# A change to a kernel

A Trainium2 kernel in raw Bass. Each change is traced through the code before it is run; then its result is given, and at the end why.

## The inputs

From the reference program:

~~~python
kernel_name = 'mk_xattn_ffn_d1_seqx_r8_a7a450'
~~~

The reference program's inputs, by name, type and shape:

~~~text
x: float32 [16, 128, 256]
ctx_1024: float32 [16, 128, 128]
L0_xattn_Wq: float32 [256, 2048]
L0_xattn_Wk: float32 [128, 2048]
L0_xattn_Wv: float32 [128, 2048]
L0_xattn_Wo: float32 [2048, 256]
L0_xattn_gq: float32 [128]
L0_xattn_gk: float32 [128]
L0_ffn_w_gate: float32 [1024, 256]
L0_ffn_w_up: float32 [1024, 256]
L0_ffn_w_down: float32 [256, 1024]
L0_ffn_ln_weight: float32 [1024]
~~~

## The kernel

This version passes the check below. Parts that the changes do not touch are left out, as marked.

~~~python
from contextlib import ExitStack
import concourse.bass as bass
from concourse import mybir
from concourse.alu_op_type import AluOpType as ALU
F32 = mybir.dt.float32
F16 = mybir.dt.float16
ACT = mybir.ActivationFunctionType
AX_X = mybir.AxisListType.X
P = 128
B, SQ, DM = 16, 128, 256
SKV, CD = 128, 128
H, D = 16, 128
INNER = H * D
FF = 1024
KT = DM // P
G, HG = 4, 4
GW = HG * D
NT = B * G
FJ = FF // P
ATT_EPS = 1e-5
LN_EPS = 1e-5
Q_EPS = 1e-5
RMS_EPS = 1e-6
TINY = 1e-15
ROUND = 12582912.0
TOP = 4096.0
H_SCALE = 256.0
Q_SHIFT = 2.0 ** -13
SQ_SHIFT = 2.0 ** -21
K_SCALE = 256.0
P_SCALE = 32768.0
O_SHIFT = 2.0 ** -12
AT_SSQ, AT_S, AT_X, AT_O, AT_E = 1, 3, 4, 6, 7
AT_T, AT_GU, AT_HT, AT_DN, AT_FO = 1, 2, 5, 6, 7
FFN_AT = NT + AT_O - AT_GU
F_CHUNKS = 12
FW = 3 * KT * FF // F_CHUNKS
PREP_AT = NT
LN_FIRST = (PREP_AT - AT_E - 1) // G
XB = 4
W_CHUNKS = 6
A_AT = {1: (0, 4), 2: (4, 8)}
LN_AT = {"start": (0, 2), 0: (2, 4), 3: (4, 6), 4: (6, 7), 5: (7, 8)}
LN_BANK = (0, 1, 2, 3, 0, 1, 2, 0)
SLOTS = 4
def build_program(nc, x, ctx, ctxT, wq, wk, wvT, wo, gq, gk, wgT, wuT, wdT, lnw, out):
    stack = ExitStack()
    with stack:
        def sb(name, shape, dt=F32):
            return stack.enter_context(nc.sbuf_tensor(name, shape, dt))
        def pb(name, shape, dt=F32):
            return stack.enter_context(nc.psum_tensor(name, shape, dt))
        def sem(name):
            return stack.enter_context(nc.semaphore(name))
        xs = sb("xs", [P, B, DM])
# ... lines 56 to 58 left out
        cTs = sb("cTs", [P, 2, B * SKV], F16)
        cs = sb("cs", [P, 2, B, CD], F16)
        As = sb("As", [P, 2, H, DM], F16)
        stage = sb("stage", [P, 6144])
        wq_f = stage[:, 0:KT * INNER].rearrange("p (k n) -> p k n", k=KT)
        wk_f = stage[:, KT * INNER:6144]
        raw = sb("raw", [P, 4096])
        cT_f = raw[:, 0:B * SKV]
        c_f = raw[:, B * SKV:4096].rearrange("p (b n) -> p b n", b=B)
        work = sb("work", [P, 8 * GW])
        wvo = sb("wvo", [P, 6144])
        A_f = wvo[:, H * CD:6144].rearrange("p (h n) -> p h n", h=H)
# ... lines 71 to 78 left out
        mv = sb("mv", [P, B, 2])
        rstd = sb("rstd", [P, B])
        negh = sb("negh", [P, 16])
        amax = sb("amax", [P, 4])
# ... lines 83 to 85 left out
        scl = sb("scl", [P, 4])
        amaxA = sb("amaxA", [P, 3])
        gmaxA = sb("gmaxA", [P, 2])
        sclA = sb("sclA", [P, 1])
# ... lines 90 to 112 left out
        pT = sb("pT", [P, 2, 2, GW], F16)
        hf = work[:, 0:XB * DM].rearrange("p (s n) -> p s n", s=XB)
        hf_late = wvo[:, 0:2 * XB * DM].rearrange("p (s n) -> p s n", s=2 * XB)
        def hf_of(b):
            return hf[:, b % XB, :] if b < 2 * XB else hf_late[:, b - 2 * XB, :]
        ohl = sb("ohl", [P, 2, 2, GW], F16)
        KQ = pb("KQ", [P, 2 * GW])
        SO = pb("SO", [P, 2 * GW])
        QB = KQ[:, GW:2 * GW]
        SB, OB = SO[:, 0:GW], SO[:, GW:2 * GW]
        TK = pb("TK", [P, 2 * GW], F16)
        EB = pb("EB", [P, 512])
        TM = pb("TM", [P, 2 * GW])
        TPf, MB = TM[:, 0:GW], TM[:, GW:2 * GW]
        TKf = TK[:, :].bitcast(F32)
        KB = (KQ[:, 0:GW], TKf)
# ... lines 129 to 132 left out
        wk_in = sem("wk_in")
        cT_in = sem("cT_in")
# ... lines 135 to 137 left out
        ffn_in = sem("ffn_in")
# ... lines 139 to 142 left out
        rstd_ok = sem("rstd_ok")
# ... lines 144 to 146 left out
        gmax_ps = sem("gmax_ps")
        scales_ok = sem("scales_ok")
        h_ok = sem("h_ok")
        hT_ps = sem("hT_ps")
        hhi_ok = sem("hhi_ok")
        hlo_ok = sem("hlo_ok")
        w_hi = sem("w_hi")
        w_lo = sem("w_lo")
        c_hi = sem("c_hi")
        c_lo = sem("c_lo")
        A_ps = sem("A_ps")
        A_cp = sem("A_cp")
# ... lines 159 to 163 left out
        A_hi = sem("A_hi")
        A_lo = sem("A_lo")
# ... lines 166 to 193 left out
        absum = sb("absum", [P, 3])
# ... lines 195 to 213 left out
        def slots(ap, n):
            return ap.rearrange("p (s n) -> p s n", s=n)
# ... lines 216 to 221 left out
        wsum_ok = sem("wsum_ok")
# ... lines 223 to 258 left out
        def straight(step, lo, hi):
            for s in range(lo, hi):
                step(s // G, s % G)
# ... lines 262 to 275 left out
        def live(b, g, off, n=NT):
            return not isinstance(b, int) or 0 <= G * b + g - off < n
        def now(b, g):
            return G * b + g if isinstance(b, int) else -1
        def batch(b, g, off):
            return b + (g - off) // G
        def need(eng, s, b, g, off, back=0):
            k = g - off + 1 - back
            if isinstance(b, int):
                if G * b + k > 0:
                    eng.wait_ge(s, G * b + k)
            else:
                eng.wait_ge(s, b * G + k)
        def need_dma(eng, s, b, g, off, back=0):
            k = g - off - back
            if isinstance(b, int):
                if G * b + k >= 0:
                    eng.wait_ge(s, 16 * ((G * b + k) // 2 + 1))
            else:
                eng.wait_ge(s, b * (8 * G) + 16 * (k // 2 + 1))
        def pairs(matmul, out, left, right, start, stop):
            for n, (i, j) in enumerate(((0, 0), (0, 1), (1, 0))):
                last = matmul(out, lhsT=left(i), rhs=right(j), start=start and n == 0, stop=stop and n == 2)
            return last
        def heads(ap):
            return ap.rearrange("p (h n) -> p h n", h=HG)
        def spread(ap, n):
            return ap.rearrange("p (h a) -> p h a", a=1).to_broadcast([P, HG, n])
        def part(n, c):
            return lambda i: (wks[:, i, c] if n == "k" else wqs[:, i, :, c])
        def group_cols(g):
            return slice(g * GW, (g + 1) * GW)
        splits = [(lambda i: cTs[:, i, 0:512], cT_f[:, 0:512], 1)]
        for g in range(G):
            splits.append((part("k", group_cols(g)), wk_f[:, group_cols(g)], 2))
            splits.append((part("q", group_cols(g)), wq_f[:, :, group_cols(g)], 0))
        def c_cols(g):
            return lambda i: cTs[:, i, group_cols(g)]
        for g in range(1, G):
            splits.append((c_cols(g), cT_f[:, group_cols(g)], 1))
        SPLIT_AT = {"start": (0, 5), 0: (5, 7), 1: (7, 9), 4: (9, 10), 5: (10, 11), 6: (11, 12)}
        W_SPLIT, CT_SPLIT = 9, 12
        ln_parts = (slice(0, LN_FIRST), slice(LN_FIRST, B))
        @block.sync
        def _(sp):
            def x_load(i):
                c = slice(XB * i, XB * i + XB)
                sp.dma_start(xs[:, c, :], x[c].rearrange("b p n -> p b n")).then_inc(x_in[i], 16)
            x_load(0)
            sp.dma_start(wk_f, wk).then_inc(wk_in, 16)
            sp.dma_start(wq_f[:, 1, :], wq[P:2 * P]).then_inc(wq_in[1], 16)
            x_load(1)
            sp.dma_start(wo_f, wo.rearrange("(h d) n -> d h n", d=D)).then_inc(wvo_in, 16)
            sp.dma_start(c_f, ctx.rearrange("b p n -> p b n")).then_inc(c_in, 16)
            x_load(2)
            x_load(3)
            for t in range(NT + 4):
                if t == 3:
                    sp.wait_ge(w_lo, W_SPLIT)
                    for c, n, w in ((0, KT, wgT), (2048, KT, wuT), (4096, FJ, wdT)):
                        sp.dma_start(stage[:, c:c + 2048].rearrange("p (k n) -> p k n", k=n),
                                     w.rearrange("(k p) n -> p k n", p=P)).then_inc(ffn_in, 16)
                if t == 12:
                    sp.wait_ge(w_lo, CT_SPLIT)
                    sp.wait_ge(c_lo, B // XB)
                    sp.dma_start(lnr, lnw.to_broadcast([P, FF])).then_inc(lnr_in, 16)
                if t >= 4:
                    k = t - 4
                    sp.wait_ge(plo_ok, k + 1)
                    if k >= 2:
                        sp.wait_ge(o_ps, k - 1)
                    sp.dma_start_transpose(pT[:, k % 2, :, :].rearrange("p a (h n) -> p (a h) n", h=HG),
                                           phl[:, k % 2, :, :].rearrange("p a n -> p (a n)")).then_inc(pT_in[k % 2], 16)
                if 1 <= t <= NT:
                    k = t - 1
                    sp.wait_ge(klo_ok, k + 1)
                    if k >= 2:
                        sp.wait_ge(s_ps, k - 1)
                    sp.dma_start_transpose(kT[:, k % 2, :, :].rearrange("p a (h n) -> p (a h) n", h=HG),
                                           khl[:, k % 2, :, :].rearrange("p a n -> p (a n)")).then_inc(kT_in[k % 2], 16)
            for t in range(B):
                sp.wait_ge(f_out, t + 1)
                sp.dma_start(out[t], fo[:, t % 2, :]).then_inc(stored[t % 2], 16)
            for i in range(2):
                sp.wait_ge(stored[i], 16 * B // 2)
        @block.gpsimd
        def _(pool):
# ... lines 363 to 374 left out
            pool.wait_ge(consts, 8)
            def roots(lo, hi):
                pool.wait_ge(stats, hi)
                c = slice(XB * lo, XB * hi)
                pool.tensor_tensor(rstd[:, c], rstd[:, c], negh[:, c], ALU.pow).then_inc(rstd_ok, 1)
            roots(0, 1)
            roots(1, 2)
            def c_low(i):
                c = slice(XB * i, XB * i + XB)
                pool.wait_ge(c_hi, i + 1)
                pool.tensor_tensor(cs[:, 1, c, :], c_f[:, c, :], cs[:, 0, c, :], ALU.subtract).then_inc(c_lo, 1)
            def ffn_roots(i):
                c = ln_parts[i]
                pool.wait_ge(f_va, i + 1)
                pool.tensor_tensor(fvar[:, c], fvar[:, c], negh[:, c], ALU.pow).then_inc(f_rs, 1)
            def step(b, g):
                if live(b, g, AT_X):
                    s = (g - AT_X) % 2
                    need(pool, rinv_ok, b, g, AT_X)
                    need_dma(pool, pT_in[s], b, g, AT_X, 2)
                    pool.tensor_tensor(heads(phl[:, s, 0, :]), heads(pe[:, s, :]), spread(rinv[:, s, :], SKV),
                                       ALU.mult).then_inc(phi_ok, 1)
                if live(b, g, 0):
                    s = g % 2
                    need(pool, qsq_ok, b, g, 0)
                    need(pool, ssq_ps, b, g, 0, 2)
                    pool.tensor_tensor(qshl[:, s, 1, :], qsq[:, s, :], qshl[:, s, 0, :],
                                       ALU.subtract).then_inc(qslo_ok, 1)
                if live(b, g, 0, NT + 1):
                    if live(b, g, 0):
                        need(pool, kse_ok, b, g, 0)
                    need(pool, qse_ok, b, g, 1)
                    need(pool, klo_ok, b, g, 0, 4)
                    need(pool, exp_ok, b, g, 0, 5)
                    pool.tensor_tensor(rkq[:, g % 4, :], kqe[:, g % 2, :], negh[:, 0:2 * HG],
                                       ALU.pow).then_inc(root_ok, 1)
                if now(b, g) in range(1, 1 + B // XB):
                    c_low(g - 1 if b == 0 else 3)
                if now(b, g) == 2:
                    roots(2, B // XB)
                if now(b, g) == PREP_AT:
                    ffn_roots(0)
            def ffn(b, g):
                if now(b, g) == 3:
                    pool.wait_ge(lnr_in, 16)
                    pool.wait_ge(wc_ok, F_CHUNKS)
                if now(b, g) == G:
                    ffn_roots(1)
                if live(b, g, 3, B):
                    s, r = (g - 3) % 2, (g - 3) % SLOTS
                    need(pool, f_hh, b, g, 3)
                    need(pool, f_hr, b, g, 3, 2)
                    pool.tensor_tensor(hw[:, s, :], hh[:, s, :], lnr, ALU.mult).then_inc(f_hw, 1)
                    need(pool, f_va2, b, g, 3)
                    need(pool, f_s2, b, g, 3, 4)
                    pool.tensor_tensor(hrr[:, r, :], hva[:, r, :], negh[:, 0:1],
                                       ALU.pow).then_inc(f_rr, 1)
            steps(pool, step, ffn)
        @block.scalar
        def _(act):
            act.dma_start(cT_f, ctxT).then_inc(cT_in, 16)
            act.dma_start(gqk[:, 0:1], gq).then_inc(g_in, 16)
            act.dma_start(gqk[:, 1:2], gk).then_inc(g_in, 16)
            act.dma_start(wq_f[:, 0, :], wq[0:P]).then_inc(wq_in[0], 16)
            act.dma_start(wvT_f, wvT.rearrange("(h d) c -> d h c", d=D)).then_inc(wvo_in, 16)
            def copy_scaled(o, i, s):
                return act.activation(o, i, ACT.Copy, scale=s)
            def ln_high(at):
                for i in range(*LN_AT.get(at, (0, 0))):
                    act.wait_ge(hT_ps, i + 1)
                    act.copy(hT[:, 0, :, 2 * i * SQ:(2 * i + 2) * SQ],
                             LN_banks[LN_BANK[i]].rearrange("p (k n) -> p k n", k=KT)).then_inc(hhi_ok, 1)
            ln_high("start")
            act.wait_ge(scales_ok, 1)
            def split(at):
                for dst, src, n in splits[slice(*SPLIT_AT.get(at, (0, 0)))]:
                    copy_scaled(dst(0), src, scl[:, n:n + 1]).then_inc(w_hi, 1)
            split("start")
            def c_high(i):
                c = slice(XB * i, XB * i + XB)
                act.wait_ge(c_in, 16)
                copy_scaled(cs[:, 0, c, :], c_f[:, c, :], scl[:, 1:2])
                copy_scaled(c_f[:, c, :], c_f[:, c, :], scl[:, 1:2]).then_inc(c_hi, 1)
            def A_out(at):
                for i in range(*A_AT.get(at, (0, 0))):
                    act.wait_ge(A_ps, i + 1)
                    act.copy(A_f[:, 2 * i:2 * i + 2, :],
                             A_banks[i % 4].rearrange("p (h n) -> p h n", h=2)).then_inc(A_cp, 1)
            def step(b, g):
                ln_high(now(b, g) - 1 if now(b, g) > 0 else None)
                if live(b, g, AT_X):
                    s = (g - AT_X) % 2
                    need(act, nb_ok, b, g, AT_X)
                    need(act, plo_ok, b, g, AT_X, 2)
                    for h in range(HG):
                        c = slice(h * SKV, (h + 1) * SKV)
                        ins = act.activation(pe[:, s, c], SB[:, c], ACT.Exp,
                                             scale=rkq[:, (g - AT_X + 1) % 4, HG + h:HG + h + 1],
                                             bias=nbias[:, s, h:h + 1], accum_out=psm[:, s, h:h + 1])
                    ins.then_inc(exp_ok, 1)
                if live(b, g, 0):
                    s = g % 2
                    need(act, q_ps, b, g, 0)
                    need(act, ssq_ps, b, g, 0, 2)
                    act.activation(qshl[:, s, 0, :], QB, ACT.Square, scale=SQ_SHIFT)
                    need(act, qslo_ok, b, g, 0, 2)
                    act.activation(qsq[:, s, :], QB, ACT.Square, scale=SQ_SHIFT).then_inc(qsq_ok, 1)
                    need(act, s_ps, b, g, 0, 4)
                    copy_scaled(qhl[:, g, 0, :], QB, gcol[:, 0:1]).then_inc(qhi_ok, 1)
                split(now(b, g))
                if not isinstance(b, int) and g == 0:
                    c = bass.ds((b - 2) * FW, FW)
                    act.wait_ge(wscl_ok, 1)
                    act.activation(stage[:, c], stage[:, c], ACT.Identity,
                                   scale=winv[:, bass.ds(b - 2, 1)], bias=roundc[:, 0:1]).then_inc(wr_ok, 1)
                if live(b, g, AT_O):
                    s = (g - AT_O) % 2
                    need(act, o_ps, b, g, AT_O)
                    need(act, e_ps, b, g, AT_O, 2)
                    act.activation(ohl[:, s, 0, :], OB, ACT.Copy, scale=O_SHIFT).then_inc(ohi_ok, 1)
                if live(b, g, 0):
                    s = g % 2
                    need(act, k_ps, b, g, 0)
                    need(act, kse_ok, b, g, 0, 2)
                    need(act, ksq_ok, b, g, 0, 1)
                    for h in range(HG):
                        c = slice(h * D, (h + 1) * D)
                        ins = act.activation(kjunk[:, c], KB[s][:, c], ACT.Square, accum_out=kss[:, s, h:h + 1])
                    ins.then_inc(ksq_ok, 1)
                A_out(now(b, g))
                if now(b, g) in range(B // XB):
                    c_high(g)
                if now(b, g) in range(3, 7):
                    act.wait_ge(Ascl_ok, 1)
                    hg = slice((4 * b + g - 3) * HG, (4 * b + g - 2) * HG)
                    copy_scaled(As[:, 0, hg, :], A_f[:, hg, :], sclA[:, 0:1]).then_inc(A_hi, 1)
            def ffn(b, g):
                if now(b, g) == 0:
                    act.wait_ge(f_nm, 1)
                    act.wait_ge(q_ps, NT)
                if now(b, g) == 2 * G - 1:
                    act.wait_ge(f_nm, 2)
                if live(b, g, 0, B):
                    s, t = g % 2, b * G + g
                    need(act, f_xr, b, g, 0, 2)
                    act.activation(fx[:, s, :], xs[:, t, :], ACT.Identity, scale=fvar[:, bass.ds(t, 1)],
                                   bias=fnm[:, bass.ds(t, 1)]).then_inc(f_fx, 1)
                if live(b, g, AT_HT + 1, B):
                    s = (g - AT_HT - 1) % 2
                    need(act, f_hT_ps, b, g, AT_HT + 1)
                    need(act, f_y, b, g, AT_HT + 1, 2)
                    act.activation(hqT[:, s, :, :], TM[:, :].rearrange("p (j n) -> p j n", j=FJ), ACT.Identity,
                                   bias=nroundc[:, 0:1]).then_inc(f_hT, 1)
                if live(b, g, 1, B):
                    s, r = (g - 1) % 2, (g - 1) % SLOTS
                    need(act, f_sx, b, g, 1)
                    need(act, f_xT_ps, b, g, 1, 2)
                    act.activation(fxr[:, s, :], fx[:, s, :], ACT.Identity, scale=xsc[:, r, :],
                                   bias=roundc[:, 0:1]).then_inc(f_xr, 1)
                if live(b, g, 3, B):
                    s, r = (g - 3) % 2, (g - 3) % SLOTS
                    need(act, f_hh, b, g, 3)
                    need(act, f_va2, b, g, 3, 4)
                    act.activation(hjunk[:, s, :], hh[:, s, :], ACT.Square,
                                   accum_out=hss[:, r, :]).then_inc(f_sq, 1)
                if live(b, g, AT_GU, B):
                    r = (g - AT_GU) % SLOTS
                    need(act, f_gu, b, g, AT_GU)
                    need(act, f_hh, b, g, AT_GU, 1)
                    act.activation(sil, KQ[:, :], ACT.Silu, scale=xcg[:, r, 0:1]).then_inc(f_sil, 1)
                if live(b, g, AT_T, B):
                    s = (g - AT_T) % 2
                    need(act, f_xT_ps, b, g, AT_T)
                    need(act, f_gu, b, g, AT_T, 2)
                    act.activation(fxT[:, s, :, :], TKf[:, 0:2 * P].rearrange("p (k n) -> p k n", k=KT),
                                   ACT.Identity, bias=nroundc[:, 0:1]).then_inc(f_xT, 1)
            steps(act, step, ffn)
        @block.vector
        def _(dve):
            count = [0]
            def link(ins):
                count[0] += 1
                ins.then_inc(chain, 1)
                dve.wait_ge(chain, count[0])
            def statistics(i):
                c = slice(XB * i, XB * i + XB)
                dve.wait_ge(x_in[i], 16)
                for b in range(c.start, c.stop):
                    ins = dve.bn_stats(st6[:, b, :], xs[:, b, :])
                link(ins)
                for b in range(c.start, c.stop):
                    ins = dve.bn_aggr(mv[:, b, :], st6[:, b, :])
                link(ins)
                dve.tensor_scalar(rstd[:, c], mv[:, c, 1], LN_EPS, H_SCALE ** -2, ALU.add,
                                  ALU.mult).then_inc(stats, 1)
            def layernorm(lo, hi):
                for b in range(lo, hi):
                    dve.wait_ge(rstd_ok, min(b // XB, 2) + 1)
                    if b in (XB, XB + 2):
                        dve.wait_ge(hT_ps, (b - XB) // 2 + 1)
                    if b == 2 * XB:
                        dve.wait_ge(A_ps, H // 2)
                    dve.tensor_scalar(hf_of(b), xs[:, b, :], mv[:, b, 0:1], rstd[:, b:b + 1],
                                      ALU.subtract, ALU.mult).then_inc(h_ok, 1)
            def amax_of(n, src):
                return dve.tensor_reduce(amax[:, n:n + 1], src, axis=AX_X, op=ALU.max, apply_absolute_value=True)
            statistics(0)
            dve.wait_ge(cT_in, 16)
            amax_of(1, cT_f)
            layernorm(0, XB)
            dve.wait_ge(wk_in, 16)
            amax_of(2, wk_f)
            dve.wait_ge(g_in, 32)
            link(dve.tensor_tensor(gg[:, :], gqk[:, 0:1], gqk[:, 1:2], ALU.mult))
            amax_of(3, gg[:, :])
            for k in range(KT):
                dve.wait_ge(wq_in[k], 16)
                ins = dve.tensor_reduce(wmax[:, k:k + 1], wq_f[:, k, :], axis=AX_X, op=ALU.max,
                                        apply_absolute_value=True)
            link(ins)
            dve.tensor_reduce(amax[:, 0:1], wmax[:, :], axis=AX_X, op=ALU.max).then_inc(amax_ok, 1)
            def ln_low(at):
                for i in range(*LN_AT.get(at, (0, 0))):
                    dve.wait_ge(hhi_ok, i + 1)
                    c = slice(2 * i * SQ, (2 * i + 2) * SQ)
                    dve.tensor_tensor(hT[:, 1, :, c], LN_banks[LN_BANK[i]].rearrange("p (k n) -> p k n", k=KT),
                                      hT[:, 0, :, c], ALU.subtract).then_inc(hlo_ok, 1)
            ln_low("start")
            dve.wait_ge(gT_ps, 1)
            link(dve.tensor_reduce(gmax[0:4, :], MB[0:4, P:2 * P], axis=AX_X, op=ALU.max))
            dve.tensor_scalar(gdiag[0:4, :], ident_f[0:4, 0:4], gmax[0:4, 0:1], None, ALU.mult).then_inc(gdiag_ok, 1)
            dve.wait_ge(gmax_ps, 1)
            link(dve.tensor_scalar(tmp[:, 0:4], MB[:, 4:8], TINY, None, ALU.max))
            link(dve.reciprocal(tmp[:, 4:8], tmp[:, 0:4]))
            link(dve.tensor_scalar(scl[:, :], tmp[:, 4:8], TOP, None, ALU.mult))
# ... lines 610 to 612 left out
            link(dve.tensor_scalar(epsk[:, :], epsk[:, :], epsk[:, :], D * Q_EPS, ALU.mult, ALU.mult))
            dve.tensor_scalar(gcol[:, :], gg[:, :], tmp[:, 7:8], Q_SHIFT, ALU.mult, ALU.mult).then_inc(scales_ok, 1)
            def split(at):
                lo, hi = SPLIT_AT.get(at, (0, 0))
                for i in range(lo, hi):
                    dst, src, n = splits[i]
                    dve.wait_ge(w_hi, i + 1)
                    dve.scalar_tensor_tensor(out=dst(1), in0=src, scalar=scl[:, n:n + 1], in1=dst(0),
                                             op0=ALU.mult, op1=ALU.subtract).then_inc(w_lo, 1)
            split("start")
            statistics(1)
            def A_max(n):
                dve.wait_ge(A_cp, 4 * n + 4)
                ins = dve.tensor_reduce(amaxA[:, n:n + 1], wvo[:, H * CD + 2048 * n:H * CD + 2048 * n + 2048],
                                        axis=AX_X, op=ALU.max, apply_absolute_value=True)
                if n == 1:
                    link(ins)
                    dve.tensor_reduce(amaxA[:, 2:3], amaxA[:, 0:2], axis=AX_X, op=ALU.max).then_inc(Amax_ok, 1)
            def variances(c):
                dve.wait_ge(f_st, c.stop)
                for t in range(c.start, c.stop):
                    ins = dve.bn_aggr(mv[:, t, :], st6[:, t, :])
                link(ins)
                dve.tensor_scalar(fvar[:, c], mv[:, c, 1], LN_EPS, None, ALU.add).then_inc(f_va, 1)
            def step(b, g):
                if now(b, g) == 0:
                    layernorm(XB, 2 * XB)
                if live(b, g, AT_X):
                    s = (g - AT_X) % 2
                    need(dve, exp_ok, b, g, AT_X)
                    need(dve, phi_ok, b, g, AT_X, 2)
                    dve.tensor_scalar(pss[:, s, :], psm[:, s, :], 1.0 / P_SCALE, None, ALU.mult).then_inc(pss_ok, 1)
                if live(b, g, AT_SSQ):
                    need(dve, ssq_ps, b, g, AT_SSQ)
                    need(dve, root_ok, b, g, AT_SSQ, 1)
                    dve.tensor_scalar(kqe[:, g % 2, HG:2 * HG], MB[:, 0:HG], epsq[:, 0:1], mulq[:, 0:1],
                                      ALU.add, ALU.mult).then_inc(qse_ok, 1)
                if live(b, g, AT_X):
                    s = (g - AT_X) % 2
                    need(dve, pss_ok, b, g, AT_X)
                    dve.reciprocal(rinv[:, s, :], pss[:, s, :]).then_inc(rinv_ok, 1)
                ln_low(now(b, g) - 1 if now(b, g) > 0 else None)
                if now(b, g) in (1, 2):
                    statistics(now(b, g) + 1)
                if now(b, g) == 3:
                    layernorm(2 * XB, 3 * XB)
                if now(b, g) in range(4, 8):
                    dve.wait_ge(A_hi, g + 1)
                    hg = slice(g * HG, (g + 1) * HG)
                    dve.scalar_tensor_tensor(out=As[:, 1, hg, :], in0=A_f[:, hg, :], scalar=sclA[:, 0:1],
                                             in1=As[:, 0, hg, :], op0=ALU.mult, op1=ALU.subtract).then_inc(A_lo, 1)
                if now(b, g) in (5, 6, 7):
                    dve.wait_ge(ffn_in, 48)
                    dve.tensor_reduce(absum[:, g - 1:g], stage[:, (g - 1) * 2048:g * 2048], axis=AX_X,
                                      op=ALU.add, apply_absolute_value=True).then_inc(wsum_ok, 1)
                if live(b, g, AT_S):
                    s = (g - AT_S) % 2
                    need(dve, s_ps, b, g, AT_S)
                    dve.tensor_reduce(smax[:, s, :], heads(SB), axis=AX_X, op=ALU.max).then_inc(smax_ok, 1)
                if live(b, g, 0):
                    s = g % 2
                    need(dve, qhi_ok, b, g, 0)
                    dve.scalar_tensor_tensor(out=qhl[:, g, 1, :], in0=QB, scalar=gcol[:, 0:1],
                                             in1=qhl[:, g, 0, :], op0=ALU.mult,
                                             op1=ALU.subtract).then_inc(qlo_ok, 1)
                if live(b, g, AT_S):
                    s, r = (g - AT_S) % 2, (g - AT_S + 1) % 4
# ... lines 680 to 714 left out
                if live(b, g, 0):
# ... lines 716 to 718 left out
                    dve.tensor_scalar(kqe[:, s, 0:HG], kss[:, s, :], epsk[:, 0:1], 2.0 ** -23,
                                      ALU.add, ALU.mult).then_inc(kse_ok, 1)
                if live(b, g, 1):
                    s, r = (g - 1) % 2, (g - 1) % 4
# ... lines 723 to 729 left out
                if (g - AT_E) % G == G - 1 and live(b, g, AT_E):
                    bb = batch(b, g, AT_E)
                    need(dve, e_ps, b, g, AT_E)
                    dve.scalar_tensor_tensor(out=xs[:, bb, :], in0=EB[:, 0:DM], scalar=osc[:, 0:1],
                                             in1=xs[:, bb, :], op0=ALU.mult, op1=ALU.add).then_inc(x1_ok, 1)
                if now(b, g) == 2:
                    A_max(0)
                    A_max(1)
                if now(b, g) == 3:
                    layernorm(3 * XB, B)
                    dve.wait_ge(AT_ps, 1)
                    dve.tensor_reduce(gmaxA[0:1, 0:1], MB[0:1, P:2 * P], axis=AX_X, op=ALU.max).then_inc(AgM_ok, 1)
                    dve.wait_ge(AgM_ps, 1)
                    link(dve.tensor_scalar(gmaxA[:, 1:2], MB[:, 4:5], TINY, None, ALU.max))
# ... lines 744 to 748 left out
                if (g - AT_E - 1) % G == G - 1 and live(b, g, AT_E + 1):
                    bb = batch(b, g, AT_E + 1)
                    dve.wait_ge(x1_ok, bb + 1)
                    dve.bn_stats(st6[:, bb, :], xs[:, bb, :]).then_inc(f_st, 1)
                if now(b, g) == 7:
                    dve.wait_ge(wgs_ok, 1)
                    dve.wait_ge(c_lo, B // XB)
                    link(dve.tensor_scalar(wmean[:, :], MB[:, 8:11], 1.0 / (DM * FF), 1e-5, ALU.mult, ALU.max))
                    n = F_CHUNKS // 3
# ... lines 758 to 762 left out
            def center(i):
                c = ln_parts[i]
                dve.wait_ge(f_rs, i + 1)
                dve.scalar_tensor_tensor(out=fnm[:, c], in0=mv[:, c, 0], scalar=-1.0, in1=fvar[:, c],
                                         op0=ALU.mult, op1=ALU.mult).then_inc(f_nm, 1)
            def ffn(b, g):
# ... lines 769 to 828 left out
                if live(b, g, 4, B):
# ... lines 830 to 832 left out
                    dve.tensor_scalar(hr[:, s, :], hw[:, s, :], hfa[:, r, :], ROUND, ALU.mult,
                                      ALU.add).then_inc(f_hr, 1)
                if live(b, g, AT_GU, B):
                    s, r = (g - AT_GU) % 2, (g - AT_GU) % SLOTS
# ... lines 837 to 843 left out
        def _(te):
            def wvo_product(i):
                for j in range(2):
                    ins = te.matmul(A_banks[i % 4][:, j * DM:(j + 1) * DM], lhsT=wvT_f[:, 2 * i + j, :],
                                    rhs=wo_f[:, 2 * i + j, :], start=True, stop=True)
                ins.then_inc(A_ps, 1)
            te.wait_ge(consts, 8)
            def ln_transposes(at):
                for i in range(*LN_AT.get(at, (0, 0))):
                    te.wait_ge(h_ok, 2 * i + 2)
                    bank = LN_banks[LN_BANK[i]]
                    if i == 7:
                        te.wait_ge(hlo_ok, 5)
                    for k in range(KT):
                        for j in range(2):
                            c = (2 * k + j) * P
                            ins = te.transpose(bank[:, c:c + P], hf_of(2 * i + j)[:, k * P:(k + 1) * P], ident_f[:, :])
                    ins.then_inc(hT_ps, 1)
            ln_transposes("start")
            te.wait_ge(amax_ok, 1)
            te.transpose(MB[0:4, P:2 * P], amax[:, :], ident_f[:, :]).then_inc(gT_ps, 1)
            te.wait_ge(gdiag_ok, 1)
            te.matmul(MB[:, 4:8], lhsT=ones_f[0:4, :], rhs=gdiag[0:4, :], start=True, stop=True).then_inc(gmax_ps, 1)
            te.wait_ge(scales_ok, 1)
            te.wait_ge(hlo_ok, 2)
            def step(b, g):
                if live(b, g, 0):
                    if now(b, g) in range(G):
                        te.wait_ge(w_lo, 3 + 2 * g)
                    if now(b, g) == 2 * G - 1:
                        te.wait_ge(w_lo, CT_SPLIT)
                        te.wait_ge(hlo_ok, B // 2)
                    tok = bass.ds(b * SKV, SKV)
                    need(te, qlo_ok, b, g, 0, 1)
                    for h in range(HG):
# ... lines 879 to 883 left out
                if live(b, g, AT_O):
                    s, bb = (g - AT_O) % 2, batch(b, g, AT_O)
                    if now(b, g) == AT_O:
                        te.wait_ge(c_lo, 1)
                        te.wait_ge(hlo_ok, 7)
                    if now(b, g) == 2 * G - 1:
                        te.wait_ge(c_lo, B // XB)
                    need_dma(te, pT_in[s], b, g, AT_O)
                    need(te, olo_ok, b, g, AT_O, 1)
                    pairs(te.matmul, OB, lambda i: cs[:, i, bb, :], lambda j: pT[:, s, j, :],
                          True, True).then_inc(o_ps, 1)
                if live(b, g, AT_S):
                    s, r = (g - AT_S) % 2, (g - AT_S) % 4
# ... lines 897 to 919 left out
                if live(b, g, 0):
                    tok = bass.ds(b * SKV, SKV)
                    need(te, klo_ok, b, g, 0, 2)
                    pairs(te.matmul, KB[g % 2], lambda i: cTs[:, i, tok],
                          lambda j: wks[:, j, g * GW:(g + 1) * GW], True, True).then_inc(k_ps, 1)
                if live(b, g, AT_E):
                    gi, s = (g - AT_E) % G, (g - AT_E) % 2
                    if now(b, g) in range(AT_E, AT_E + G):
                        te.wait_ge(A_lo, gi + 1)
                    if now(b, g) == AT_E:
                        te.wait_ge(hlo_ok, 6)
                    if now(b, g) != AT_E and gi == 0:
                        te.wait_ge(x1_ok, batch(b, g, AT_E))
                    need(te, olo_ok, b, g, AT_E)
# ... lines 934 to 939 left out
                if now(b, g) == 1:
                    te.wait_ge(wvo_in, 32)
                    te.wait_ge(hlo_ok, 4)
                for i in range(*A_AT.get(now(b, g), (0, 0))):
                    if i >= 4:
# ... lines 945 to 959 left out
            def ffn(b, g):
                if now(b, g) == AT_DN:
                    te.wait_ge(x1_ok, B)
                if now(b, g) == AT_T:
                    te.wait_ge(klo_ok, NT)
                if now(b, g) == AT_GU:
                    te.wait_ge(wc_ok, F_CHUNKS)
                    for s in (klo_ok, qlo_ok, exp_ok, olo_ok):
                        te.wait_ge(s, NT)
                if now(b, g) == AT_HT:
                    te.wait_ge(hlo_ok, B // 2)
                    te.wait_ge(qse_ok, NT)
                if live(b, g, AT_GU, B):
                    s = (g - AT_GU) % 2
                    need(te, f_xT, b, g, AT_GU)
                    need(te, f_hh, b, g, AT_GU, 1)
                    for banks, w in ((KQ, wgq), (SO, wuq)):
                        for i in range(2):
                            for k in range(KT):
                                ins = te.matmul(banks[:, i * 512:(i + 1) * 512], lhsT=fxT[:, s, k, :],
                                                rhs=w[:, k, i * 512:(i + 1) * 512],
                                                start=k == 0, stop=k == KT - 1)
                    ins.then_inc(f_gu, 1)
                if live(b, g, AT_HT, B):
                    s = (g - AT_HT) % 2
                    need(te, f_hr, b, g, AT_HT)
                    need(te, f_hT, b, g, AT_HT, 1)
                    for j in range(FJ):
                        ins = te.transpose(TM[:, j * P:(j + 1) * P], hr[:, s, j * P:(j + 1) * P], ident_f[:, :])
                    ins.then_inc(f_hT_ps, 1)
                if live(b, g, AT_T, B):
                    s = (g - AT_T) % 2
                    need(te, f_xr, b, g, AT_T)
                    need(te, f_xT, b, g, AT_T, 1)
                    for k in range(KT):
                        ins = te.transpose(TKf[:, k * P:(k + 1) * P], fxr[:, s, k * P:(k + 1) * P], ident_f[:, :])
                    ins.then_inc(f_xT_ps, 1)
                if live(b, g, AT_DN, B):
                    s = (g - AT_DN) % 2
                    need(te, f_hT, b, g, AT_DN)
                    need(te, f_out, b, g, AT_DN, 1)
                    for j in range(FJ):
                        ins = te.matmul(EB[:, 0:DM], lhsT=hqT[:, s, j, :], rhs=wdq[:, j, :],
                                        start=j == 0, stop=j == FJ - 1)
                    ins.then_inc(f_y, 1)
            steps(te, step, ffn)
_OUT = (B, SQ, DM)
def kernel(x, ctx_1024, L0_xattn_Wq, L0_xattn_Wk, L0_xattn_Wv, L0_xattn_Wo, L0_xattn_gq, L0_xattn_gk,
# ... lines 1008 to 1029 left out
    args = [nc.dram_tensor(k, v.shape, mybir.dt.from_np(v.dtype), kind="ExternalInput").ap()
            for k, v in arrays.items()]
    args.append(nc.dram_tensor("out_0", _OUT, F32, kind="ExternalOutput").ap())
# ... lines 1033 to 1036 left out
~~~

## The check

Each version is built for the chip and then run in the instruction-level simulator with its race detector on. The run must end, and the outputs must be finite and agree with the reference within bounds. A version can fail by a data race, a semaphore race, a deadlock, NaN or inf, wrong values, a read of memory that it has not written, or a refusal by the build. The simulator fills memory that was never written with NaN and refuses most reads of bytes that still belong to an earlier tile.

## Change 1, to the kernel above

~~~diff
--- before.py
+++ after.py
@@ -40,8 +40,10 @@
 XB = 4
 W_CHUNKS = 6
 A_AT = {1: (0, 4), 2: (4, 8)}
-LN_AT = {"start": (0, 2), 0: (2, 4), 3: (4, 6), 4: (6, 7), 5: (7, 8)}
-LN_BANK = (0, 1, 2, 3, 0, 1, 2, 0)
+LN_AT = {"start": (0, 2), 0: (2, 4), 3: (4, 5), 4: (5, 6), 5: (6, 7), 6: (7, 8)}
+LN_POOL = {2: 8, 3: 10, 4: 12, 5: 14}
+A_HI = {4: (0, 1), 5: (1, 2), 6: (2, 4)}
+LN_BANK = (0, 1, 2, 3, 0, 1, 0, 1)
 SLOTS = 4
 def build_program(nc, x, ctx, ctxT, wq, wk, wvT, wo, gq, gk, wgT, wuT, wdT, lnw, out):
     stack = ExitStack()
@@ -113,6 +115,8 @@
         pT = sb("pT", [P, 2, 2, GW], F16)
         hf = work[:, 0:XB * DM].rearrange("p (s n) -> p s n", s=XB)
         hf_late = wvo[:, 0:2 * XB * DM].rearrange("p (s n) -> p s n", s=2 * XB)
+        junk0 = work[:, 6 * GW:8 * GW].bitcast(F16)
+        junk1 = work[:, 0:2 * GW].bitcast(F16)
         def hf_of(b):
             return hf[:, b % XB, :] if b < 2 * XB else hf_late[:, b - 2 * XB, :]
         ohl = sb("ohl", [P, 2, 2, GW], F16)
@@ -147,11 +151,15 @@
         gmax_ps = sem("gmax_ps")
         scales_ok = sem("scales_ok")
         h_ok = sem("h_ok")
+        hp_ok = sem("hp_ok")
         hT_ps = sem("hT_ps")
         hhi_ok = sem("hhi_ok")
         hlo_ok = sem("hlo_ok")
         w_hi = sem("w_hi")
         w_lo = sem("w_lo")
+        wp_sc = sem("wp_sc")
+        wp_lo = sem("wp_lo")
+        asum_ok = sem("asum_ok")
         c_hi = sem("c_hi")
         c_lo = sem("c_lo")
         A_ps = sem("A_ps")
@@ -305,16 +313,21 @@
             return lambda i: (wks[:, i, c] if n == "k" else wqs[:, i, :, c])
         def group_cols(g):
             return slice(g * GW, (g + 1) * GW)
-        splits = [(lambda i: cTs[:, i, 0:512], cT_f[:, 0:512], 1)]
-        for g in range(G):
-            splits.append((part("k", group_cols(g)), wk_f[:, group_cols(g)], 2))
-            splits.append((part("q", group_cols(g)), wq_f[:, :, group_cols(g)], 0))
         def c_cols(g):
             return lambda i: cTs[:, i, group_cols(g)]
+        def k_split(g):
+            return part("k", group_cols(g)), wk_f[:, group_cols(g)], 2
+        def q_split(g):
+            return part("q", group_cols(g)), wq_f[:, :, group_cols(g)], 0
+        splits = [q_split(0), (c_cols(0), cT_f[:, group_cols(0)], 1), k_split(0)]
+        for g in range(1, G):
+            splits += [k_split(g), q_split(g)]
         for g in range(1, G):
             splits.append((c_cols(g), cT_f[:, group_cols(g)], 1))
-        SPLIT_AT = {"start": (0, 5), 0: (5, 7), 1: (7, 9), 4: (9, 10), 5: (10, 11), 6: (11, 12)}
-        W_SPLIT, CT_SPLIT = 9, 12
+        HI_AT = {"start": (0, 5), 0: (5, 7), 1: (7, 9), 4: (9, 10), 5: (10, 11), 6: (11, 12)}
+        LO_AT = {"start": (0, 3), 4: (9, 10), 5: (10, 11), 6: (11, 12)}
+        POOL_LO_AT = {"start": (3, 5), 0: (5, 7), 1: (7, 9)}
+        W_SPLIT, WP_SPLIT, CT_SPLIT = 3, 6, 6
         ln_parts = (slice(0, LN_FIRST), slice(LN_FIRST, B))
         @block.sync
         def _(sp):
@@ -332,6 +345,7 @@
             for t in range(NT + 4):
                 if t == 3:
                     sp.wait_ge(w_lo, W_SPLIT)
+                    sp.wait_ge(wp_lo, WP_SPLIT)
                     for c, n, w in ((0, KT, wgT), (2048, KT, wuT), (4096, FJ, wdT)):
                         sp.dma_start(stage[:, c:c + 2048].rearrange("p (k n) -> p k n", k=n),
                                      w.rearrange("(k p) n -> p k n", p=P)).then_inc(ffn_in, 16)
@@ -377,7 +391,22 @@
                 pool.wait_ge(stats, hi)
                 c = slice(XB * lo, XB * hi)
                 pool.tensor_tensor(rstd[:, c], rstd[:, c], negh[:, c], ALU.pow).then_inc(rstd_ok, 1)
+            def split_low(at):
+                lo, hi = POOL_LO_AT.get(at, (0, 0))
+                for i in range(lo, hi):
+                    dst, src, n = splits[i]
+                    pool.wait_ge(w_hi, i + 1)
+                    pool.tensor_scalar(src, src, scl[:, n:n + 1], None, ALU.mult).then_inc(wp_sc, 1)
+                    pool.wait_ge(wp_sc, i - 2)
+                    pool.tensor_tensor(dst(1), src, dst(0), ALU.subtract).then_inc(wp_lo, 1)
+            def layernorm_pool(b0):
+                for b in range(b0, b0 + 2):
+                    pool.wait_ge(rstd_ok, 3)
+                    pool.wait_ge(A_ps, H // 2)
+                    pool.tensor_scalar(hf_of(b), xs[:, b, :], mv[:, b, 0:1], rstd[:, b:b + 1],
+                                       ALU.subtract, ALU.mult).then_inc(hp_ok, 1)
             roots(0, 1)
+            split_low("start")
             roots(1, 2)
             def c_low(i):
                 c = slice(XB * i, XB * i + XB)
@@ -412,6 +441,10 @@
                     c_low(g - 1 if b == 0 else 3)
                 if now(b, g) == 2:
                     roots(2, B // XB)
+                if now(b, g) in LN_POOL:
+                    layernorm_pool(LN_POOL[now(b, g)])
+                if now(b, g) >= 0:
+                    split_low(now(b, g))
                 if now(b, g) == PREP_AT:
                     ffn_roots(0)
             def ffn(b, g):
@@ -444,10 +477,14 @@
                     act.wait_ge(hT_ps, i + 1)
                     act.copy(hT[:, 0, :, 2 * i * SQ:(2 * i + 2) * SQ],
                              LN_banks[LN_BANK[i]].rearrange("p (k n) -> p k n", k=KT)).then_inc(hhi_ok, 1)
+            for i, (s, src) in enumerate(((cT_in, cT_f), (wk_in, wk_f))):
+                act.wait_ge(s, 16)
+                act.wait_ge(asum_ok, i)
+                act.activation(junk0, src, ACT.Abs, accum_out=amax[:, i + 1:i + 2]).then_inc(asum_ok, 1)
             ln_high("start")
             act.wait_ge(scales_ok, 1)
             def split(at):
-                for dst, src, n in splits[slice(*SPLIT_AT.get(at, (0, 0)))]:
+                for dst, src, n in splits[slice(*HI_AT.get(at, (0, 0)))]:
                     copy_scaled(dst(0), src, scl[:, n:n + 1]).then_inc(w_hi, 1)
             split("start")
             def c_high(i):
@@ -504,10 +541,16 @@
                 A_out(now(b, g))
                 if now(b, g) in range(B // XB):
                     c_high(g)
-                if now(b, g) in range(3, 7):
+                for i in range(*A_HI.get(now(b, g), (0, 0))):
                     act.wait_ge(Ascl_ok, 1)
-                    hg = slice((4 * b + g - 3) * HG, (4 * b + g - 2) * HG)
+                    hg = slice(i * HG, (i + 1) * HG)
                     copy_scaled(As[:, 0, hg, :], A_f[:, hg, :], sclA[:, 0:1]).then_inc(A_hi, 1)
+                if now(b, g) in (4, 5, 6):
+                    act.wait_ge(ffn_in, 48)
+                    act.wait_ge(hT_ps, 4)
+                    act.wait_ge(wsum_ok, g if b == 1 else 0)
+                    act.activation(junk1, stage[:, g * 2048:(g + 1) * 2048], ACT.Abs,
+                                   accum_out=absum[:, g:g + 1]).then_inc(wsum_ok, 1)
             def ffn(b, g):
                 if now(b, g) == 0:
                     act.wait_ge(f_nm, 1)
@@ -569,21 +612,14 @@
                                   ALU.mult).then_inc(stats, 1)
             def layernorm(lo, hi):
                 for b in range(lo, hi):
-                    dve.wait_ge(rstd_ok, min(b // XB, 2) + 1)
+                    dve.wait_ge(rstd_ok, b // XB + 1)
                     if b in (XB, XB + 2):
                         dve.wait_ge(hT_ps, (b - XB) // 2 + 1)
-                    if b == 2 * XB:
-                        dve.wait_ge(A_ps, H // 2)
                     dve.tensor_scalar(hf_of(b), xs[:, b, :], mv[:, b, 0:1], rstd[:, b:b + 1],
                                       ALU.subtract, ALU.mult).then_inc(h_ok, 1)
             def amax_of(n, src):
                 return dve.tensor_reduce(amax[:, n:n + 1], src, axis=AX_X, op=ALU.max, apply_absolute_value=True)
             statistics(0)
-            dve.wait_ge(cT_in, 16)
-            amax_of(1, cT_f)
-            layernorm(0, XB)
-            dve.wait_ge(wk_in, 16)
-            amax_of(2, wk_f)
             dve.wait_ge(g_in, 32)
             link(dve.tensor_tensor(gg[:, :], gqk[:, 0:1], gqk[:, 1:2], ALU.mult))
             amax_of(3, gg[:, :])
@@ -591,18 +627,21 @@
                 dve.wait_ge(wq_in[k], 16)
                 ins = dve.tensor_reduce(wmax[:, k:k + 1], wq_f[:, k, :], axis=AX_X, op=ALU.max,
                                         apply_absolute_value=True)
+                if k == 0:
+                    layernorm(0, XB)
             link(ins)
             dve.tensor_reduce(amax[:, 0:1], wmax[:, :], axis=AX_X, op=ALU.max).then_inc(amax_ok, 1)
-            def ln_low(at):
-                for i in range(*LN_AT.get(at, (0, 0))):
+            def ln_low(lo, hi):
+                for i in range(lo, hi):
                     dve.wait_ge(hhi_ok, i + 1)
                     c = slice(2 * i * SQ, (2 * i + 2) * SQ)
                     dve.tensor_tensor(hT[:, 1, :, c], LN_banks[LN_BANK[i]].rearrange("p (k n) -> p k n", k=KT),
                                       hT[:, 0, :, c], ALU.subtract).then_inc(hlo_ok, 1)
-            ln_low("start")
+            ln_low(0, 1)
             dve.wait_ge(gT_ps, 1)
             link(dve.tensor_reduce(gmax[0:4, :], MB[0:4, P:2 * P], axis=AX_X, op=ALU.max))
             dve.tensor_scalar(gdiag[0:4, :], ident_f[0:4, 0:4], gmax[0:4, 0:1], None, ALU.mult).then_inc(gdiag_ok, 1)
+            ln_low(1, 2)
             dve.wait_ge(gmax_ps, 1)
             link(dve.tensor_scalar(tmp[:, 0:4], MB[:, 4:8], TINY, None, ALU.max))
             link(dve.reciprocal(tmp[:, 4:8], tmp[:, 0:4]))
@@ -613,7 +652,7 @@
             link(dve.tensor_scalar(epsk[:, :], epsk[:, :], epsk[:, :], D * Q_EPS, ALU.mult, ALU.mult))
             dve.tensor_scalar(gcol[:, :], gg[:, :], tmp[:, 7:8], Q_SHIFT, ALU.mult, ALU.mult).then_inc(scales_ok, 1)
             def split(at):
-                lo, hi = SPLIT_AT.get(at, (0, 0))
+                lo, hi = LO_AT.get(at, (0, 0))
                 for i in range(lo, hi):
                     dst, src, n = splits[i]
                     dve.wait_ge(w_hi, i + 1)
@@ -651,20 +690,17 @@
                     s = (g - AT_X) % 2
                     need(dve, pss_ok, b, g, AT_X)
                     dve.reciprocal(rinv[:, s, :], pss[:, s, :]).then_inc(rinv_ok, 1)
-                ln_low(now(b, g) - 1 if now(b, g) > 0 else None)
+                if now(b, g) > 0:
+                    ln_low(*LN_AT.get(now(b, g) - 1, (0, 0)))
                 if now(b, g) in (1, 2):
                     statistics(now(b, g) + 1)
-                if now(b, g) == 3:
-                    layernorm(2 * XB, 3 * XB)
-                if now(b, g) in range(4, 8):
-                    dve.wait_ge(A_hi, g + 1)
-                    hg = slice(g * HG, (g + 1) * HG)
-                    dve.scalar_tensor_tensor(out=As[:, 1, hg, :], in0=A_f[:, hg, :], scalar=sclA[:, 0:1],
-                                             in1=As[:, 0, hg, :], op0=ALU.mult, op1=ALU.subtract).then_inc(A_lo, 1)
-                if now(b, g) in (5, 6, 7):
-                    dve.wait_ge(ffn_in, 48)
-                    dve.tensor_reduce(absum[:, g - 1:g], stage[:, (g - 1) * 2048:g * 2048], axis=AX_X,
-                                      op=ALU.add, apply_absolute_value=True).then_inc(wsum_ok, 1)
+                if now(b, g) > 0:
+                    for i in range(*A_HI.get(now(b, g) - 1, (0, 0))):
+                        dve.wait_ge(A_hi, i + 1)
+                        hg = slice(i * HG, (i + 1) * HG)
+                        dve.scalar_tensor_tensor(out=As[:, 1, hg, :], in0=A_f[:, hg, :], scalar=sclA[:, 0:1],
+                                                 in1=As[:, 0, hg, :], op0=ALU.mult,
+                                                 op1=ALU.subtract).then_inc(A_lo, 1)
                 if live(b, g, AT_S):
                     s = (g - AT_S) % 2
                     need(dve, s_ps, b, g, AT_S)
@@ -736,7 +772,6 @@
                     A_max(0)
                     A_max(1)
                 if now(b, g) == 3:
-                    layernorm(3 * XB, B)
                     dve.wait_ge(AT_ps, 1)
                     dve.tensor_reduce(gmaxA[0:1, 0:1], MB[0:1, P:2 * P], axis=AX_X, op=ALU.max).then_inc(AgM_ok, 1)
                     dve.wait_ge(AgM_ps, 1)
@@ -850,10 +885,13 @@
             te.wait_ge(consts, 8)
             def ln_transposes(at):
                 for i in range(*LN_AT.get(at, (0, 0))):
-                    te.wait_ge(h_ok, 2 * i + 2)
+                    if i < XB:
+                        te.wait_ge(h_ok, 2 * i + 2)
+                    else:
+                        te.wait_ge(hp_ok, 2 * i + 2 - 2 * XB)
                     bank = LN_banks[LN_BANK[i]]
-                    if i == 7:
-                        te.wait_ge(hlo_ok, 5)
+                    if i >= 6:
+                        te.wait_ge(hlo_ok, i - 1)
                     for k in range(KT):
                         for j in range(2):
                             c = (2 * k + j) * P
@@ -861,6 +899,7 @@
                     ins.then_inc(hT_ps, 1)
             ln_transposes("start")
             te.wait_ge(amax_ok, 1)
+            te.wait_ge(asum_ok, 2)
             te.transpose(MB[0:4, P:2 * P], amax[:, :], ident_f[:, :]).then_inc(gT_ps, 1)
             te.wait_ge(gdiag_ok, 1)
             te.matmul(MB[:, 4:8], lhsT=ones_f[0:4, :], rhs=gdiag[0:4, :], start=True, stop=True).then_inc(gmax_ps, 1)
@@ -868,8 +907,10 @@
             te.wait_ge(hlo_ok, 2)
             def step(b, g):
                 if live(b, g, 0):
-                    if now(b, g) in range(G):
-                        te.wait_ge(w_lo, 3 + 2 * g)
+                    if now(b, g) == 0:
+                        te.wait_ge(w_lo, 1)
+                    if now(b, g) in range(1, G):
+                        te.wait_ge(wp_lo, 2 * g)
                     if now(b, g) == 2 * G - 1:
                         te.wait_ge(w_lo, CT_SPLIT)
                         te.wait_ge(hlo_ok, B // 2)
@@ -885,7 +926,7 @@
                     s, bb = (g - AT_O) % 2, batch(b, g, AT_O)
                     if now(b, g) == AT_O:
                         te.wait_ge(c_lo, 1)
-                        te.wait_ge(hlo_ok, 7)
+                        te.wait_ge(hlo_ok, 3)
                     if now(b, g) == 2 * G - 1:
                         te.wait_ge(c_lo, B // XB)
                     need_dma(te, pT_in[s], b, g, AT_O)
@@ -920,6 +961,8 @@
                 if live(b, g, 0):
                     tok = bass.ds(b * SKV, SKV)
                     need(te, klo_ok, b, g, 0, 2)
+                    if now(b, g) == 0:
+                        te.wait_ge(w_lo, W_SPLIT)
                     pairs(te.matmul, KB[g % 2], lambda i: cTs[:, i, tok],
                           lambda j: wks[:, j, g * GW:(g + 1) * GW], True, True).then_inc(k_ps, 1)
                 if live(b, g, AT_E):
@@ -927,7 +970,7 @@
                     if now(b, g) in range(AT_E, AT_E + G):
                         te.wait_ge(A_lo, gi + 1)
                     if now(b, g) == AT_E:
-                        te.wait_ge(hlo_ok, 6)
+                        te.wait_ge(hlo_ok, B // 2)
                     if now(b, g) != AT_E and gi == 0:
                         te.wait_ge(x1_ok, batch(b, g, AT_E))
                     need(te, olo_ok, b, g, AT_E)
~~~

### Trace

1. Hunks in order.
 - Constants: `LN_AT` moves i=4..7 to steps 3,4,5,6; new `LN_POOL`, `A_HI`; `LN_BANK` ends 0,1,0,1.
 - `junk0`, `junk1`: F16 views of `work`.
 - Semaphores `hp_ok`, `wp_sc`, `wp_lo`, `asum_ok`.
 - `splits` reordered; `HI_AT`, `LO_AT`, `POOL_LO_AT`; W_SPLIT 3, WP_SPLIT 6, CT_SPLIT 6.
 - SP t==3: adds the `wp_lo` wait.
 - Pool: `split_low`, `layernorm_pool`.
 - ACT: Abs sums into `amax[:,1:3]` and `absum`; `A_hi` at steps 4-6.
 - DVE: loses the `amax_of(1/2)`, late layernorm and `absum` work; `ln_low` takes bounds; `A_lo` now comes one step after ACT.
 - TE: waits on `hp_ok`, `asum_ok`, `wp_lo`; AT_O waits hlo 3, AT_E waits hlo 8.

2. Split counts. The list is q0, c0, k0, k1, q1, k2, q2, k3, q3, c1, c2, c3. DVE takes 0-2 (w_lo 3) and 9-11 (w_lo 6). Pool takes 3-8: wp_lo 2 after "start", 4 after step 0, 6 after step 1. TE at step g waits `wp_lo, 2 * g`: 2, 4, 6, matching k1/q1, k2/q2, k3/q3. Step 0 waits w_lo 1 for q0, and `W_SPLIT` 3 before its K product. `pool.wait_ge(wp_sc, i - 2)` gives 1 at i=3 and 6 at i=8. The counts agree.

3. In-place scaling by Pool: `pool.tensor_scalar(src, src, ...)` follows `w_hi` i+1, so ACT's read is finished. DVE's maximum over `wq_f` precedes `scales_ok`, which ACT waits on. ACT's Abs read of `wk_f` precedes TE's `asum_ok, 2`, hence scales too. SP overwrites `stage` only after w_lo 3 and wp_lo 6, so all nine weight splits are done. Operands are SBUF, which Pool may access.

4. Does a sum instead of a maximum in `amax[:,1:3]` break values? `accum_out` adds, so the scale becomes 4096 over a sum of 2048 magnitudes, and operands land near 2.5 instead of near 1000. A hi/lo F16 pair still resolves about 2^-24 at that size. K is later normalised by its own root, with `epsk` built beside the scales. O scaled by 2^-12 is of order 1. The construction of `osc` is left out, but it must already follow the measured scale. No overflow or gross loss appears.

5. Junk buffers. GW=512: `junk0` is work columns 3072..4095, i.e. 2048 F16, matching `cT_f` and `wk_f`. `hf` is columns 0..1023, so disjoint. The two Abs writes are separated by `asum_ok`. `junk1` overlays `hf`, and `act.wait_ge(hT_ps, 4)` closes the last `hf` reads (i=0..3). Successive writes wait wsum_ok 0, 1, 2. The other aliases of `work` are left out.

6. Pool layernorm. Step 2 runs `roots(2, 4)`, then b=8,9; steps 3,4,5 run 10/11, 12/13, 14/15. hp_ok reaches 2, 4, 6, 8. TE wants 2i+2-8: 2, 4, 6, 8 at steps 3, 4, 5, 6. `stats` 4 covers `mv`. `A_ps` 8 frees columns 0..2047 of `wvo`.

 The removed route through DVE also implied A_cp 8, since `A_max` came before the late layernorm. Could TE transpose i=4 over an A bank still being read? The SB, OB, EB and TPf banks are the free ones then; the old waits point to bank 1 as EB, 2 as OB, 0 as TPf, leaving 3 as SB. Scores at step 3 write SB and need their own A copy wait inside left-out lines. This point cannot be settled from print; it is possible, not certain.

7. Bank reuse: i=6 (bank 0, TE step 5) waits hlo 5, i.e. i=4 subtracted in DVE step 4. i=7 (bank 1, TE step 6) waits hlo 6, i.e. i=5 in DVE step 5. AT_O needs bank 2, last used by i=2: hlo 3. AT_E needs bank 1, last used by i=7: hlo 8. Sound as data ordering.

8. A path: ACT steps 4, 5, 6 emit A_hi 1, 2, 4; DVE steps 5, 6, 7 emit A_lo 1, 2, 4. TE wants 1..4 at steps 7..10. Available in time. `absum` at ACT steps 4, 5, 6 waits ffn_in 48, issued at SP t==3, which needs only Pool step 1. No loop there.

9. When does hlo_ok reach 8? i=7 now has key 6: TE transposes it in step 6, ACT copies it at the top of step 7 (`ln_high(now(b, g) - 1 ...)`), and DVE subtracts it in step 7 (`ln_low(*LN_AT.get(now(b, g) - 1, (0, 0)))`). Before, key 5 put that in DVE step 6.

 TE at the top of step 7 has the unchanged lines `if now(b, g) == 2 * G - 1:` and `te.wait_ge(hlo_ok, B // 2)`: it must see 8 before issuing anything of step 7. So is DVE's step 7 able to reach `ln_low` while TE stands there?

10. DVE step 7 (b=1, g=3), in queue order. First `need(dve, exp_ok, b, g, AT_X)`: k=0, so exp_ok 4. ACT's fourth Exp is in its step 7, after ln_high(7), which needs hT_ps 8 from TE step 6; its scores are from TE step 6. That resolves.

 Next `need(dve, ssq_ps, b, g, AT_SSQ)`: k=3-1+1=3, so ssq_ps 7, the sum for group index 6. Then root_ok 6, from Pool step 5. Then `rinv`. Only after these comes `ln_low(7, 8)`.

 Who makes ssq_ps 7? A TE matmul whose block is left out. `AT_SSQ, AT_S, AT_X, AT_O, AT_E = 1, 3, 4, 6, 7` are the stage offsets; TE's printed stages use AT_S, AT_O and AT_E under those names, so index 6 with offset 1 belongs to TE step 7. TE's step begins with the `live(b, g, 0)` block carrying the hlo wait, so the sum sits behind it.

11. The cycle, then: TE step 7 waits hlo_ok 8; hlo_ok 8 needs DVE's ln_low(7), queued behind DVE's wait for ssq_ps 7; ssq_ps 7 needs TE past its hlo wait. VectorE's queue is strict FIFO by the Trainium skill (page PSUM — Partial Sum Buffer), and TensorE's reordering only pulls weight loads ahead, so neither stream steps around its wait.

 Does the old code have the same shape? There hlo 8 came from DVE step 6, needing ssq_ps 6, made in TE step 6 before the step 7 wait. The old `hlo_ok, 4` wait at TE step 1 matches DVE step 1, but stands late in TE's step, after the S region where the sum can sit. So only the new placement closes the loop. If TE instead forms the sum for index t within step t, ssq_ps 7 exists already and the loop opens; the offset's name speaks against this.

12. Weighing. The cycle of step 11 would occur on every schedule, at step 7, and ends the run before any output. The A bank ordering of step 6 is only possible and appears covered by a score-bank wait. Splits, junk buffers and the sum scaling close. The forecast is that TE and DVE stand waiting on each other at step 7.

Verdict before the run: it deadlocks (chance of passing: 27 in 100).

### Result

The version deadlocked.

~~~text
DeadlockException: Deadlock detected!
simulate(): machine quiescent with 5 timeline(s) still parked — deadlock:
  Core 0: DVE waits for PE, PE waits for DVE.
  The program has branches, so an instruction said to be still to come may never run.
  Core 0: DVE is stuck at I-2045 (EventSemaphore, just before kernel.py:687): ssq_ps (Sem156) is 6 and must be >= 7. PE I-3604 (Matmult, kernel.py:958) would add 1, but comes 50 instructions after I-3549, where PE is stuck; 13 more instructions would add to it.
  Core 0: PE is stuck at I-3549 (EventSemaphore, just before kernel.py:306): hlo_ok (Sem126) is 7 and must be >= 8. DVE I-2050 (TensorTensor, kernel.py:638) would add 1, but comes 3 instructions after I-2045, where DVE is stuck.
  Core 0: SP is stuck at I-89 (EventSemaphore, just before kernel.py:361): plo_ok (Sem165) is 3 and must be >= 4. DVE I-2072 (TensorScalarPtr, kernel.py:747) would add 1, but comes 16 instructions after I-2045, where DVE is stuck; 16 more instructions would add to it.
  Core 0: ACT is stuck at I-1100 (EventSemaphore, just before kernel.py:516): q_ps (Sem151) is 7 and must be >= 8. PE I-3573 (Matmult, kernel.py:306) would add 1, but comes 24 instructions after I-3549, where PE is stuck; 12 more instructions would add to it.
  Core 0: PL is stuck at I-614 (EventSemaphore, just before kernel.py:424): rinv_ok (Sem162) is 3 and must be >= 4. DVE I-2048 (Reciprocal, kernel.py:692) would add 1, but comes 2 instructions after I-2045, where DVE is stuck; 16 more instructions would add to it.
~~~

## Trying a fix

Step 11 found this: PE at I-3549 holds hlo_ok 7 of 8, DVE at I-2045 holds ssq_ps 6 of 7. PE's missing increment, I-3604, precedes the AT_E block, whose own `hlo_ok, B // 2` wait also falls in step 7; the wait at the step's top must go.

~~~diff
--- before.py
+++ after.py
@@ -914,5 +914,4 @@
                     if now(b, g) == 2 * G - 1:
                         te.wait_ge(w_lo, CT_SPLIT)
-                        te.wait_ge(hlo_ok, B // 2)
                     tok = bass.ds(b * SKV, SKV)
                     need(te, qlo_ok, b, g, 0, 1)
~~~

The sum for ssq_ps 7 issues before the AT_E block, so DVE reaches ln_low(7, 8) and the kept wait is met. Step 7's query product reads batch 1, covered by hlo_ok 2; later batches follow the AT_E wait, still in step 7. The likely bank of i=7 is EB, first rewritten there. Remaining risk: left-out waits late in step 7, or a race or value fault that the early stop hid. Chance of passing: 85 in 100.

The patched version passed the check.

The run confirms that the cycle is gone and that no second fault hid behind it under this check; the patched version was not run on a chip. The patch cures the fault and gives up no part of the change: the full count is still awaited at `AT_E`, in the same step. That step 7's query product reads only batch 1, and that i=7 uses `EB`, were guesses at left-out lines, which a pass does not prove.

## Why change 1 failed

The rule: an increment must not stand, on its own engine, behind a wait that can be met only after the waiting engine has passed its own wait. It follows from in-order streams and from waits for at least a count.

Before the change, key 5 of `LN_AT` put the eighth `hlo_ok` in DVE step 6, whose waits TE met before it opened step 7. The key `6: (7, 8)` took that lead away.

A chip would likely hang too (not run): these are semaphore waits in in-order streams, and the Trainium skill (page Debugging Trainium Hangs) lists unsatisfiable waits as a cause of hangs.

The trace in hindsight. Steps 9 to 11 decided it. The message settles step 10's inference, from the name `AT_SSQ`, that the sum sits behind TE's wait; its block is left out.

Step 1 overstates two differences: i=4 stays under key 3, and `A_lo` came one step after ACT before the change as well.

Step 8's `A_lo` counts hold: `A_HI` read at `now(b, g) - 1` gives 1, 2 and 4 in DVE steps 5, 6 and 7. Its "which needs only Pool step 1" is too strong: SP first passes `t` 1 and 2, where it waits for `klo_ok` 1 and 2. Step 3's "all nine weight splits" counts c0 among them; eight are of weights.

Step 6's banks were guessed from the old waits. Its doubt about `A_cp` did not come true: the patched version adds no such wait and passes. Step 4's use of `osc` also rested on left-out lines.

To carry over. When one piece of a software pipeline moves a step later, recheck each unchanged count that waits for it: the increment must not stand, on its own engine, behind a wait that needs the waiting engine to go on past its own.
